# A change to a kernel

A Trainium2 kernel in raw Bass. Each change is traced through the code before it is run; then its result is given, and at the end why.

## The kernel

This version passes the check below. Parts that the changes do not touch are left out, as marked.

~~~python
import itertools
from contextlib import ExitStack
import numpy as np
import concourse.bass as bass
from concourse import mybir
P = 128
ALU = mybir.AluOpType
ACT = mybir.ActivationFunctionType
AX = mybir.AxisListType
F32 = mybir.dt.float32
BF16 = mybir.dt.bfloat16
I32 = mybir.dt.int32
# ... lines 13 to 33 left out
    core = Core()
    core.nc, core.ctx = nc, ctx
    core.B, core.S, core.D = x_in.shape
    def sb(name, shape, dt=F32):
        return ctx.enter_context(nc.sbuf_tensor(name, shape, dt))
    core.x = sb("x", [P, core.B, core.S])
    core.mod = sb("mod", [P, LAYERS, 6, core.B])
    core.ident = sb("ident", [P, P])
    core.mean_w = sb("mean_w", [P, P])
    core.center_w = sb("center_w", [P, P])
    core.eps = sb("eps", [P, 1])
    core.bf_raw = sb("bf_raw", [P, 2, 4, P])
    return core
def stage_load(core, T):
    nc, B, S = core.nc, core.B, core.S
    TT = B * S // P
    with ExitStack() as ctx:
        sg = Signals(nc, ctx, "ld")
# ... lines 52 to 85 left out
        def _(pool):
            pool.memset(core.ident[:, :], 0.0).then_inc(sg["zero"], 1)
# ... lines 88 to 90 left out
            pool.affine_select(out=core.ident[:, :], in_=core.ident[:, :], compare_op=ALU.not_equal, fill=1.0,
                               base=0, pattern=[[-1, P]], channel_multiplier=1).then_inc(sg["ident"], 1)
            pool.wait_ge(sg["ident"], 1)
            pool.wait_ge(sg["const"], 2)
            pool.tensor_tensor(core.center_w[:, :], core.ident[:, :], core.mean_w[:, :], ALU.subtract).then_inc(sg["const"], 1)
        @block.tensor
        def _(pe):
            pe.wait_ge(sg["ident"], 1)
            pe.wait_ge(sg["c_in"], 16 * LAYERS)
            pe.transpose(ps_c[:, :], c_rows[:, :], core.ident[0:LAYERS * B, 0:LAYERS * B]).then_inc(sg["c_turned"], 1)
# ... lines 101 to 115 left out
        def _(dve):
# ... lines 117 to 132 left out
            nc.vector.tensor_copy(graw[:, :, 1, :], mods[:, :, GATE_B, :]).then_inc(sg["gate"], 1)
            dve.wait_ge(sg["gate"], 1)
# ... lines 135 to 137 left out
            nc.vector.tensor_scalar(gsign[:, :, :, :], graw[:, :, :, :], 0.0, 2.0, ALU.is_ge, ALU.mult).then_inc(sg["gate"], 1)
            dve.wait_ge(sg["gate"], 2)
            nc.vector.tensor_scalar(gsign[:, :, :, :], gsign[:, :, :, :], -1.0, None, ALU.add).then_inc(sg["gate"], 1)
            dve.wait_ge(sg["gate"], 3)
# ... lines 142 to 144 left out
def stage_store(core, out):
    nc, B, S = core.nc, core.B, core.S
    TT = B * S // P
    groups = TT // 4
    with ExitStack() as ctx:
        sg = Signals(nc, ctx, "st")
# ... lines 151 to 175 left out
def wait(eng, sem, value):
    if not isinstance(value, int) or value > 0:
        eng.wait_ge(sem, value)
# ... lines 179 to 188 left out
class AdaNorm:
    def __init__(self, core, ctx, sg, layer, shift, scale, buffers=None):
        nc = core.nc
        self.core, self.sg, self.layer, self.shift, self.scale = core, sg, layer, shift, scale
        self.items = core.B // 2
        W = self.W = 2 * core.S
# ... lines 195 to 202 left out
    def pe(self, pe, between=lambda n: None):
        sg, core = self.sg, self.core
        for n in range(self.items + 1):
            between(n)
            if n < self.items:
                if n >= 4:
                    pe.wait_ge(sg["ln_normed"], n - 3)
                pe.matmul(self.cen[:, n % 4, :], core.center_w[:, :], self.x_item(n), start=True, stop=True).then_inc(sg["ln_centered"], 1)
            if n >= 1:
                m = n - 1
                if m >= 2:
                    pe.wait_ge(sg["ln_log"], m - 1)
                pe.wait_ge(sg["ln_square"], m + 1)
                pe.matmul(self.var[:, m % 2, :], core.mean_w[:, :], self.sq[:, m % 2, :], start=True, stop=True).then_inc(sg["ln_var"], 1)
    def act(self, act):
        nc, sg, core = self.core.nc, self.sg, self.core
        act.preload_act_table_set(LOG_EXP)
        for n in range(self.items + 1):
# ... lines 221 to 225 left out
            if n >= 1:
                m = n - 1
                act.wait_ge(sg["ln_var"], m + 1)
                if m >= 4:
                    act.wait_ge(sg["ln_normed"], m - 3)
# ... lines 231 to 233 left out
    def dve(self, dve, between=lambda n: None):
        nc, sg, core = self.core.nc, self.sg, self.core
        between(0)
        for m in range(self.items):
            between(m + 1)
            dve.wait_ge(sg["ln_rstd"], m + 1)
            h = self.h[:, 2 * m:2 * m + 2, :].rearrange("p b s -> p (b s)")
            nc.vector.tensor_tensor(h, self.cen[:, m % 4, :], self.rstd[:, m % 4, :], ALU.mult).then_inc(sg["ln_normed"], 1)
            dve.wait_ge(sg["ln_normed"], m + 1)
            for b in (2 * m, 2 * m + 1):
                last = nc.vector.tensor_scalar(self.h[:, b, :], self.h[:, b, :], core.mod[:, self.layer, self.scale, b:b + 1],
                                               core.mod[:, self.layer, self.shift, b:b + 1], ALU.mult, ALU.add)
            last.then_inc(sg["h"], 1)
def add_residual(core, sg, dve, n, tmp, b, layer, gate):
    xb = core.x[:, bass.ds(b, 1), :].rearrange("p b s -> p (b s)")
    return core.nc.vector.scalar_tensor_tensor(out=xb, in0=tmp, scalar=core.mod[:, layer, gate, bass.ds(b, 1)],
                                               in1=xb, op0=ALU.mult, op1=ALU.add)
# ... lines 251 to 255 left out
class SmallHeads:
    H, DH = 16, 8
    def __init__(self, core, ctx, sg, name, causal, v_cols):
        nc, S = core.nc, core.S
        self.core, self.sg, self.causal, self.v_cols = core, sg, causal, v_cols
        def sb(n, shape, dt=F32):
            return ctx.enter_context(nc.sbuf_tensor(f"{name}_{n}", shape, dt))
        def psum(n, shape, dt=F32):
            return ctx.enter_context(nc.psum_tensor(f"{name}_{n}", shape, dt))
# ... lines 265 to 284 left out
    def pool_consts(self, pool):
        sg, nc = self.sg, self.core.nc
# ... lines 287 to 292 left out
        pool.tensor_copy(self.identb[:, :], self.core.ident[:, :]).then_inc(sg["mask"], 1)
    def pe(self, pe, n, j):
        sg, H = self.sg, self.H
        def scores(h):
            g, r = h // 4, 32 * (h % 4)
            wait(pe, sg["exp"], H * n + h - 2)
            for qt in range(2):
                ks = self.keys(qt)
                last = pe.matmul(self.ps_s[:, h % 3, qt, 0:ks], self.q[r:r + 8, j, g, qt * P:(qt + 1) * P],
                                 self.k[r:r + 8, j, g, 0:ks], start=True, stop=not self.causal, tile_position=(r, 0))
                if self.causal:
                    last = pe.matmul(self.ps_s[:, h % 3, qt, ks - P:ks], self.identb[:, :], self.mask[:, :],
                                     start=False, stop=True)
            last.then_inc(sg["scores"], 1)
        def turn(h):
            pe.wait_ge(sg["exp"], H * n + h + 1)
            wait(pe, sg["probT"], H * n + h - 1)
            for qt, kt in self.blocks:
                last = pe.transpose(self.ps_t[:, h % 2, kt, qt * P:(qt + 1) * P],
                                    self.prob[:, h % 3, qt, kt * P:(kt + 1) * P], self.core.ident[:, :])
            last.then_inc(sg["turned"], 1)
        def values(h):
            pe.wait_ge(sg["probT"], H * n + h + 1)
            if h == 0:
                wait(pe, sg["heads_out"], n)
            for qt in range(2):
                kts = [kt for a, kt in self.blocks if a == qt]
                for kt in kts:
                    last = pe.matmul(self.ps_o[:, qt, h, :], self.probT[:, h % 2, kt, qt * P:(qt + 1) * P],
                                     self.v_of(j, kt, h), start=(kt == kts[0]), stop=(kt == kts[-1]))
            last.then_inc(sg["values"], 1)
        for s in range(H + 3):
            if s < H:
                scores(s)
            if 2 <= s < H + 2:
                turn(s - 2)
            if s >= 3:
                values(s - 3)
    def dve(self, dve, n, j):
        nc, sg, H = self.core.nc, self.sg, self.H
        def copy(h):
            dve.wait_ge(sg["turned"], H * n + h + 1)
            wait(dve, sg["values"], H * n + h - 1)
            if self.causal:
                nc.vector.tensor_copy(self.probT[:, h % 2, 0, :], self.ps_t[:, h % 2, 0, :])
                nc.vector.tensor_copy(self.probT[:, h % 2, 1, P:2 * P], self.ps_t[:, h % 2, 1, P:2 * P]).then_inc(sg["probT"], 1)
            else:
                nc.vector.tensor_copy(self.probT[:, h % 2, :, :], self.ps_t[:, h % 2, :, :]).then_inc(sg["probT"], 1)
        for s in range(H + 2):
            if s < H:
                dve.wait_ge(sg["scores"], H * n + s + 1)
                if s == 0:
                    wait(dve, sg["exp"], H * (n - 1))
                if self.causal:
                    for qt in range(2):
                        last = nc.vector.tensor_reduce(self.nmax[:, j, s, qt:qt + 1], self.ps_s[:, s % 3, qt, 0:self.keys(qt)],
                                                       AX.X, ALU.max, negate=True)
                else:
                    last = nc.vector.tensor_reduce(self.nmax[:, j, s, :], self.ps_s[:, s % 3, :, :], AX.X, ALU.max, negate=True)
                last.then_inc(sg["max"], 1)
            if s >= 2:
                copy(s - 2)
    def act(self, act, n, j):
        nc, sg, H = self.core.nc, self.sg, self.H
# ... lines 357 to 367 left out
        nc, sg, H = self.core.nc, self.sg, self.H
# ... lines 369 to 377 left out
def shape_constants(T):
    f32 = np.float32
    out = {}
    S, DH, H = T["L0_attn_x"].shape[1], 8, 16
# ... lines 382 to 409 left out
    E = T["L2_ffn_router_w"].shape[1]
# ... lines 411 to 472 left out
def stage_binary_ffn(core, T):
    nc, B, S = core.nc, core.B, core.S
    H = T["L3_ffn_w1"].shape[0]
    HT = H // P
    W = 2 * S
    with ExitStack() as ctx:
        sg = Signals(nc, ctx, "bf")
        def sb(name, shape, dt=F32):
            return ctx.enter_context(nc.sbuf_tensor("bf_" + name, shape, dt))
        def psum(name, shape, dt=F32):
            return ctx.enter_context(nc.psum_tensor("bf_" + name, shape, dt))
        ps_w = psum("ps_w", [P, 2, HT, P])
        ln = AdaNorm(core, ctx, sg, 3, SHIFT_B, SCALE_B)
# ... lines 486 to 495 left out
        items = B // 2
# ... lines 497 to 503 left out
        def _(pe):
# ... lines 505 to 513 left out
            pe.wait_ge(sg["ln_normed"], items)
            pe.wait_ge(sg["h"], items)
# ... lines 516 to 577 left out
        self.nc, self.sg, self.name = core.nc, sg, name
# ... lines 579 to 587 left out
        nc, sg, name = self.nc, self.sg, self.name
# ... lines 589 to 594 left out
        sg, name = self.sg, self.name
# ... lines 596 to 600 left out
        nc, sg, name, shape = self.nc, self.sg, self.name, [P, self.blocks, 16]
# ... lines 602 to 638 left out
def stage_fp4_ffn(core, T):
    nc, B, S = core.nc, core.B, core.S
    I = T["L0_ffn_w_gate"].shape[0]
# ... lines 642 to 645 left out
    with ExitStack() as ctx:
        sg = Signals(nc, ctx, "fp")
        def sb(name, shape, dt=F32):
            return ctx.enter_context(nc.sbuf_tensor("fp_" + name, shape, dt))
        def psum(name, shape, dt=F32):
            return ctx.enter_context(nc.psum_tensor("fp_" + name, shape, dt))
        ln = AdaNorm(core, ctx, sg, 0, SHIFT_B, SCALE_B)
# ... lines 653 to 662 left out
        gate = sb("gate", [P, 2, I])
# ... lines 664 to 693 left out
        def _(pool):
# ... lines 695 to 697 left out
            def first():
# ... lines 699 to 706 left out
        def _(pe):
# ... lines 708 to 713 left out
            def turn_weights():
                pe.wait_ge(sg["qw_done"], 1)
                m = 0
                for k in range(2):
                    for t in range(IT):
                        wait(pe, sg["wT"], m - 1)
                        src = wraw[:, (k * IT + t) * DB:(k * IT + t + 1) * DB, :].rearrange(flat)
                        pe.transpose((ps_t, ps_o)[m % 2][:, 0:P], src, core.ident[:, :]).then_inc(sg["w_turned"], 1)
                        m += 1
                for t in range(IT):
                    pe.wait_ge(sg["wT"], m - 1)
                    pe.transpose((ps_t, ps_o)[m % 2][0:rows[t], 0:P], down[:, t * P:t * P + rows[t]], core.ident[:, :]).then_inc(sg["w_turned"], 1)
                    m += 1
                pe.wait_ge(sg["wT"], m)
            def project(n):
# ... lines 729 to 739 left out
                last.then_inc(sg["up"], 1)
# ... lines 741 to 752 left out
            def first():
                ln.pe(pe)
                pe.wait_ge(sg["ln_normed"], B // 2)
# ... lines 756 to 769 left out
        def _(act):
            def fixed(n, j):
                wait(act, sg["h_turned"], n - 1)
                act.copy(h_fixed[:, j, :], ln.h[:, bass.ds(n, 1), :].rearrange("p b s -> p (b s)")).then_inc(sg["h_fixed"], 1)
            def tokens(n):
                act.wait_ge(sg["h_turned"], n + 1)
                wait(act, sg["qx_done"], n)
                act.copy(h_tok[:, :, :].rearrange(flat), ps_a[:, 0:S]).then_inc(sg["h_tok"], 1)
                qx.act(act, n, h_tok[:, :, :], sg["h_tok"])
            def weights():
                m = 0
                for k in range(2):
                    for t in range(IT):
                        act.wait_ge(sg["w_turned"], m + 1)
                        act.copy(wgu[:, k, t * P:t * P + rows[t]], (ps_t, ps_o)[m % 2][:, 0:rows[t]]).then_inc(sg["wT"], 1)
                        m += 1
                for t in range(IT):
                    act.wait_ge(sg["w_turned"], m + 1)
                    act.copy(wd[0:rows[t], t, :], (ps_t, ps_o)[m % 2][0:rows[t], 0:P]).then_inc(sg["wT"], 1)
                    m += 1
            def gates(n):
                act.wait_ge(sg["qx_taken"], n + 1)
                wait(act, sg["up"], n)
                act.copy(hqT[:, :, :].rearrange(flat), ps_b[:, 0:S]).then_inc(sg["hqT"], 1)
                act.wait_ge(sg["up"], n + 1)
                wait(act, sg["hid"], n)
                nc.scalar.activation(gate[:, :, :], ps_g[:, :, 0:I], ACT.Silu).then_inc(sg["silu"], 1)
            def hidden_turned(n, tiles=range(IT)):
                wait(act, sg["out"], n)
                for t in tiles:
                    act.wait_ge(sg["qh_taken"], IT * n + t + 1)
                    act.copy(hidT[0:rows[t], t, :], ps_t[0:rows[t], 0:S]).then_inc(sg["hidT"], 1)
            def first():
# ... lines 803 to 828 left out
        def _(dve):
# ... lines 830 to 832 left out
            def hidden(n):
                dve.wait_ge(sg["silu"], n + 1)
                wait(dve, sg["qh_sign"], n)
                nc.vector.tensor_tensor(hid[:, :, :], gate[:, :, :], ps_u[:, :, 0:I], ALU.mult).then_inc(sg["hid"], 1)
# ... lines 837 to 845 left out
            def first():
# ... lines 847 to 870 left out
def stage_gqa_attention(core, T):
    nc, B, S = core.nc, core.B, core.S
    H, DH, R, K, TOP = 16, 8, 4, 32, 16
    PAIRS, GROUPS = H // 2 * B, H // R * B
    ITEM = H // 2
    SLOTS = ITEM * (B + 4)
    with ExitStack() as ctx:
        sg = Signals(nc, ctx, "gq")
        def sb(name, shape, dt=F32):
            return ctx.enter_context(nc.sbuf_tensor("gq_" + name, shape, dt))
        def psum(name, shape, dt=F32):
            return ctx.enter_context(nc.psum_tensor("gq_" + name, shape, dt))
        ln = AdaNorm(core, ctx, sg, 2, SHIFT_A, SCALE_A)
# ... lines 884 to 911 left out
        LOADS = 9
        block = ctx.enter_context(nc.Block())
        @block.sync
        def _(sp):
# ... lines 916 to 921 left out
            sp.dma_start(bv[:, :], T["L2_attn_bv"].rearrange("(a n) -> a n", a=1).to_broadcast([P, 32])).then_inc(sg["w_in"], 16)
# ... lines 923 to 926 left out
        def _(pool):
# ... lines 928 to 935 left out
            pool.wait_ge(sg["w_in"], 16 * LOADS)
# ... lines 937 to 959 left out
        def _(pe):
            ln.pe(pe)
            pe.wait_ge(sg["ln_normed"], B // 2)
            pe.wait_ge(sg["h"], B // 2)
            pe.wait_ge(sg["w_in"], 16 * LOADS)
# ... lines 965 to 1032 left out
            def turn_out(G):
                pe.wait_ge(sg["o_sb"], G + 1)
                pe.wait_ge(sg["q_shifted"], min(G + 4, GROUPS))
# ... lines 1036 to 1049 left out
            for slot in range(SLOTS):
# ... lines 1051 to 1068 left out
                first, second = due(slot, 3, 1, PAIRS), due(slot, 8, 1, PAIRS)
# ... lines 1070 to 1077 left out
        def _(act):
            ln.act(act)
            act.wait_ge(sg["w_in"], 16 * LOADS)
# ... lines 1081 to 1096 left out
            def out_copy(G):
# ... lines 1098 to 1100 left out
                act.copy(o_sb[:, G % 2, :], ps_o[:, 0, :]).then_inc(sg["o_sb"], 1)
            def feat(n):
# ... lines 1103 to 1105 left out
                act.copy(o_feat[:, n % 2, :], ps_i[:, 0, :]).then_inc(sg["o_feat"], 1)
# ... lines 1107 to 1124 left out
        def _(dve):
            ln.dve(dve)
            dve.wait_ge(sg["w_in"], 16 * LOADS)
# ... lines 1128 to 1145 left out
            def maxima(p):
                G = p // 2
                dve.wait_ge(sg["scores"], 2 * (p + 1))
                if p % 2 == 0 and G >= 2:
                    dve.wait_ge(sg["max_turned"], G - 1)
                if p >= 1:
                    dve.wait_ge(sg["row_max"], 4 * p)
                for side in range(2):
                    c = 32 * (2 * (p % 2) + side) + TOP
                    for qt in range(2):
                        last = nc.vector.tensor_tensor_reduce(
                            out=masked[:, side, qt, P * (1 - qt):S], in0=ps_s[:, side, qt, 0:P * (qt + 1)], in1=mask[:, P * (1 - qt):S],
                            scale=1.0, scalar=-3e38, op0=ALU.add, op1=ALU.max,
                            accum_out=nmax[:, G % 2, qt, c:c + 1]).then_inc(sg["row_max"], 1)
# ... lines 1160 to 1193 left out
def stage_diff_attention(core, T):
    nc, B, S = core.nc, core.B, core.S
    H, DH, R, K = 16, 8, 4, 32
    PAIRS, GROUPS = H // 2 * B, H // R * B
    ITEM = H // 2
    SLOTS = ITEM * (B + 4)
    with ExitStack() as ctx:
        sg = Signals(nc, ctx, "df")
        def sb(name, shape, dt=F32):
            return ctx.enter_context(nc.sbuf_tensor("df_" + name, shape, dt))
        def psum(name, shape, dt=F32):
            return ctx.enter_context(nc.psum_tensor("df_" + name, shape, dt))
        ln = AdaNorm(core, ctx, sg, 1, SHIFT_A, SCALE_A)
# ... lines 1207 to 1236 left out
        LOADS = 8
        block = ctx.enter_context(nc.Block())
        @block.sync
        def _(sp):
# ... lines 1241 to 1244 left out
            sp.dma_start(bv[:, :], T["L1_attn_bv"].rearrange("(a n) -> a n", a=1).to_broadcast([P, P])).then_inc(sg["w_in"], 16)
# ... lines 1246 to 1255 left out
        def _(pe):
            ln.pe(pe)
            pe.wait_ge(sg["ln_normed"], B // 2)
            pe.wait_ge(sg["h"], B // 2)
            pe.wait_ge(sg["w_in"], 16 * LOADS)
# ... lines 1261 to 1320 left out
            def turn_out(G):
                pe.wait_ge(sg["o_sb"], G + 1)
                pe.wait_ge(sg["q_shifted"], min(G + 4, GROUPS))
# ... lines 1324 to 1344 left out
            for slot in range(SLOTS):
# ... lines 1346 to 1352 left out
                if (G := due(slot, 11, 2, GROUPS)) is not None:
                    weigh(G)
                if (G := due(slot, 13, 2, GROUPS)) is not None:
# ... lines 1356 to 1364 left out
                first, second = due(slot, 3, 1, PAIRS), due(slot, 8, 1, PAIRS)
                for half in range(2):
                    for side in range(2):
                        if first is not None:
                            scores(first, side, half)
# ... lines 1370 to 1373 left out
        def _(act):
# ... lines 1375 to 1377 left out
            act.wait_ge(sg["w_in"], 16 * LOADS)
# ... lines 1379 to 1396 left out
            def out_copy(G):
# ... lines 1398 to 1400 left out
                act.copy(o_sb[:, G % 2, :], ps_o[:, 0, :]).then_inc(sg["o_sb"], 1)
# ... lines 1402 to 1420 left out
            for slot in range(SLOTS):
# ... lines 1422 to 1424 left out
                if (G := due(slot, 12, 2, GROUPS)) is not None:
# ... lines 1426 to 1437 left out
        def _(dve):
            dve.wait_ge(sg["w_in"], 16 * LOADS)
# ... lines 1440 to 1468 left out
            def maxima(p):
                G = p // 2
                dve.wait_ge(sg["scores"], 2 * (p + 1))
                if p % 2 == 0 and G >= 2:
                    dve.wait_ge(sg["max_turned"], G - 1)
                for side in range(2):
                    last = nc.vector.tensor_reduce(nmax[:, G % 2, :, 32 * (2 * (p % 2) + side) + DH], ps_s[:, side, :, :], AX.X,
                                                   ALU.max, negate=True)
                last.then_inc(sg["max"], 1)
# ... lines 1478 to 1481 left out
            def normalise(G):
# ... lines 1483 to 1489 left out
                for t in range(2):
                    last = nc.vector.tensor_tensor(o_tok[:, n % 2, t, 32 * g:32 * g + 32].rearrange("p (r d) -> p r d", r=R),
                                                   turned[:, t, :, 0:DH],
                                                   recip[:, G % 2, t, :].rearrange("p (r a) -> p r a", a=1).to_broadcast([P, R, DH]), ALU.mult)
# ... lines 1494 to 1510 left out
            for slot in range(SLOTS):
# ... lines 1512 to 1516 left out
                if (G := due(slot, 6, 2, GROUPS)) is not None:
                    shift(G)
                if (G := due(slot, 13, 2, GROUPS)) is not None:
# ... lines 1520 to 1526 left out
                if (p := due(slot, 3, 1, PAIRS)) is not None:
                    maxima(p)
def stage_causal_attention(core, T):
    nc, B, S = core.nc, core.B, core.S
    OT = T["L3_attn_w_q"].shape[0] // P
    INV = float(OT * P) ** -0.5
    with ExitStack() as ctx:
        sg = Signals(nc, ctx, "ca")
        def sb(name, shape, dt=F32):
            return ctx.enter_context(nc.sbuf_tensor("ca_" + name, shape, dt))
        def psum(name, shape, dt=F32):
            return ctx.enter_context(nc.psum_tensor("ca_" + name, shape, dt))
        ln = AdaNorm(core, ctx, sg, 3, SHIFT_A, SCALE_A)
# ... lines 1540 to 1589 left out
        def _(pe):
# ... lines 1591 to 1596 left out
            pe.wait_ge(sg["ln_normed"], B // 2)
# ... lines 1598 to 1602 left out
            def scores(n, j):
                pe.wait_ge(sg["q"], n + 1)
                for t in range(2):
                    last = pe.transpose(ps_m[:, j, 0, t * P:(t + 1) * P], h_fixed[:, j, t * P:(t + 1) * P], core.ident[:, :])
# ... lines 1607 to 1611 left out
            def turn(n, j):
                pe.wait_ge(sg["normed"], n + 1)
                wait(pe, sg["probT"], n - 1)
                for m in range(3):
                    last = pe.transpose(ps_t[:, j, m, :], prob[:, j, m, :], core.ident[:, :])
# ... lines 1617 to 1640 left out
        def _(act):
            ln.act(act)
            def queries(n, j):
                act.wait_ge(sg["queries"], n + 1)
                wait(act, sg["scores"], n - 1)
                act.copy(q[:, j, :], ps_m[:, j, 1, :]).then_inc(sg["q"], 1)
            def tokens(n, j):
                act.wait_ge(sg["h_turned"], n + 1)
                wait(act, sg["mixed"], n - 1)
                act.copy(h_tok[:, j, :, :].rearrange("p a b -> p (a b)"), ps_m[:, j, 0, :]).then_inc(sg["h_tok"], 1)
# ... lines 1651 to 1655 left out
            def turned(n, j):
                act.wait_ge(sg["turned"], n + 1)
                wait(act, sg["mixed"], n - 1)
                act.copy(probT[:, j, :, :], ps_t[:, j, 0:3, :]).then_inc(sg["probT"], 1)
            def mixed(n, j):
                act.wait_ge(sg["mixed"], n + 1)
                wait(act, sg["out"], n - 1)
                act.copy(mix[:, j, :], ps_c[:, j, 0, :]).then_inc(sg["mix"], 1)
# ... lines 1664 to 1676 left out
        def _(dve):
# ... lines 1678 to 1682 left out
            def maxima(n, j):
                dve.wait_ge(sg["scores"], n + 1)
                wait(dve, sg["turned"], n - 1)
                nc.vector.scalar_tensor_tensor(out=prob[:, j, :, :].rearrange("p a b -> p (a b)"),
                                               in0=ps_s[:, j, 0:3, :].rearrange("p a b -> p (a b)"), scalar=INV,
                                               in1=mask[:, :, :].rearrange("p a b -> p (a b)"), op0=ALU.mult,
                                               op1=ALU.add).then_inc(sg["masked"], 1)
                dve.wait_ge(sg["masked"], n + 1)
                wait(dve, sg["exp"], n - 1)
                nc.vector.tensor_reduce(nmax[:, j, 0:1], prob[:, j, 0, :], AX.X, ALU.max, negate=True)
                nc.vector.tensor_reduce(nmax[:, j, 1:2], prob[:, j, 1:3, :].rearrange("p a b -> p (a b)"), AX.X, ALU.max,
                                        negate=True).then_inc(sg["max"], 1)
# ... lines 1695 to 1705 left out
            def step(k, j):
                if live(k - SCORE):
                    maxima(k - SCORE, 1 - j)
# ... lines 1709 to 1713 left out
def stage_local_transformer(core, T):
    nc, B, S = core.nc, core.B, core.S
# ... lines 1716 to 1723 left out
    with ExitStack() as ctx:
        sg = Signals(nc, ctx, "lt")
        def sb(name, shape, dt=F32):
            return ctx.enter_context(nc.sbuf_tensor("lt_" + name, shape, dt))
        def psum(name, shape, dt=F32):
            return ctx.enter_context(nc.psum_tensor("lt_" + name, shape, dt))
        z = sb("z", [P, 2, WINDOWS, 8, WIN])
        parts = z[:, :, :, :, :].rearrange("p a w i q -> p (a w i q)").rearrange("p (k w) -> p k w", k=8)
        ln = AdaNorm(core, ctx, sg, 1, SHIFT_B, SCALE_B, [parts[:, 0:2, :], parts[:, 2:6, :]])
# ... lines 1733 to 1770 left out
        ps = psum("ps", [P, 4, 2 * 512])
        X0, X1, X2, X3 = (ps[:, i, :] for i in range(4))
# ... lines 1773 to 1803 left out
        def _(sp):
# ... lines 1805 to 1816 left out
            def front_weights(l):
# ... lines 1818 to 1820 left out
                sp.dma_start(scales[:, :, :, :].rearrange("p a b d -> p (a b d)"),
                             T["L1_scales"][one, :].to_broadcast([P, 4 * DH])).then_inc(sg["front_in"], 16)
# ... lines 1823 to 1881 left out
        def _(pool):
# ... lines 1883 to 1890 left out
            def ident_at(r):
                return core.ident[r:r + WIN, r:r + WIN].rearrange("p (w i) -> p w i", w=1)
            for r in range(0, P, WIN):
                first, last = (0, 1) if r % 64 else (1, 4)
                pool.tensor_copy(place[r:r + WIN, WIN * first:WIN * last].rearrange("p (w i) -> p w i", i=WIN),
                                 ident_at(r).to_broadcast([WIN, last - first, WIN])).then_inc(sg["zeros"], 1)
            pool.wait_ge(sg["zeros"], 10)
            for t in range(2):
                pool.tensor_copy(mask[:, t, :, :], maskf[:, t, :, :].to_broadcast([P, H // 2, 2 * WIN])).then_inc(sg["zeros"], 1)
# ... lines 1900 to 1904 left out
            def unit_length(m, u):
                pool.wait_ge(sg["added"], 4 * m.n + u + 1)
                pool.wait_ge(sg["rnorm"], 4 * m.n + u + 1)
                pool.tensor_tensor(qk[:, u, :, :], qk[:, u, :, :], rnorm[:, u, :, :].to_broadcast([P, H, DH]),
                                   ALU.mult).then_inc(sg["qk"], 1)
            def normalize(m, t):
                pool.wait_ge(sg["recip"], 2 * m.n + t + 1)
                pool.tensor_tensor(prob[:, t, :, :], prob[:, t, :, :], total[:, t, :, :].to_broadcast([P, H, 2 * WIN]),
# ... lines 1913 to 1928 left out
        def _(pe):
# ... lines 1930 to 1933 left out
            pe.wait_ge(sg["ln_normed"], B // 2)
# ... lines 1935 to 1947 left out
            def turn_qk(m, u, to):
                pe.wait_ge(sg["qk"], 4 * m.n + u + 1)
                for g in range(H // 2):
                    last = pe.transpose(to[:, P * g:P * g + P], qk[:, u, 2 * g:2 * g + 2, :].rearrange("p a b -> p (a b)"), core.ident[:, :])
# ... lines 1952 to 1967 left out
            def turn_x(m, to):
                for i, w in enumerate(EARLY):
                    last = pe.transpose(to[:, P * i:P * i + P], xs[:, m.j, WIN * w:WIN * w + P], core.ident[:, :])
                last.then_inc(sg["x_turned"], 1)
            def turn_p(m, t, to):
                pe.wait_ge(sg["prob"], 2 * m.n + t + 1)
                for i in range(H // 2):
                    last = pe.transpose(to[:, P * i:P * i + P], prob[:, t, 2 * i:2 * i + 2, :].rearrange("p a c -> p (a c)"), core.ident[:, :])
                last.then_inc(sg["p_turned"], 1)
            def weigh(m, i, to):
                t, pair = i // 2, i % 2
                for w in (2 * pair, 2 * pair + 1):
                    for k in range(2):
                        r, c = 64 * k, 512 * k + 256 * (w % 2)
                        copy, i_w = window(4 * t + w, k)
                        last = pe.matmul(to[:, c:c + 256], xw[r:r + 64, copy, i_w, :],
# ... lines 1984 to 1999 left out
            def up(n, k, to):
                for t in range(FT):
                    c = FF * (1 - k) + P * t
                    last = pe.matmul(to[0:frows[t], S * t:S * t + S], w_1[:, c:c + frows[t]], xn[:, :], start=True, stop=True)
                last.then_inc(sg["f_up"], 1)
# ... lines 2005 to 2009 left out
            def body(back, front, layer_ends=False):
# ... lines 2011 to 2057 left out
                if n:
# ... lines 2059 to 2062 left out
                    up(n, 0, X3)
# ... lines 2064 to 2067 left out
                if n:
                    up(n, 1, X1)
# ... lines 2070 to 2101 left out
        def _(act):
# ... lines 2103 to 2120 left out
            def turned_qk(m, u, src):
# ... lines 2122 to 2125 left out
                act.copy(dst, src.rearrange("p (g s) -> p g s", s=P)).then_inc(sg["qkT"], 1)
# ... lines 2127 to 2129 left out
            def turned_p(m, t, src):
                act.wait_ge(sg["p_turned"], 2 * m.n + t + 1)
                act.wait_ge(sg["z_made"], 8 * m.n + 4 * t - 4)
                act.copy(probT[:, t, :, :].rearrange("p i q -> p (i q)"), src).then_inc(sg["pT"], 1)
            def turned_x(m):
# ... lines 2135 to 2137 left out
                act.copy(xw[:, 0, :, :].rearrange("p w d -> p (w d)"), X3[:, 0:4 * P]).then_inc(sg["xw"], 1)
            def weighed(n, i, src):
# ... lines 2140 to 2142 left out
                act.copy(dst, src.rearrange("p (k c) -> p k c", k=2)).then_inc(sg["z"], 1)
# ... lines 2144 to 2203 left out
            def next_layer(l, back, front):
                body(back, front)
                for k in range(2):
                    act.wait_ge(sg["fold_made"], 2 * (l + 1))
                    act.copy(fold[:, k, :, :].rearrange("p g n -> p (g n)"), (X1, X3)[k]).then_inc(sg["folded"], 1)
# ... lines 2209 to 2213 left out
        def _(dve):
# ... lines 2215 to 2220 left out
            def rotate(m, u):
# ... lines 2222 to 2226 left out
                nc.vector.tensor_tensor(qk[:, u, :, :], src, table[:, t, a, 0, :, :].to_broadcast([P, H, DH]), ALU.mult)
                dve.wait_ge(sg["added"], 4 * m.n + u - 1)
                for k in range(2):
                    last = nc.vector.tensor_tensor(rot[:, u % 2, :, HD * k:HD * k + HD], src[:, :, HD * (1 - k):HD * (1 - k) + HD],
                                                   table[:, t, a, 1, :, HD * k:HD * k + HD].to_broadcast([P, H, HD]), ALU.mult)
# ... lines 2232 to 2236 left out
            def softmax(m, t, src):
# ... lines 2238 to 2242 left out
                nc.vector.tensor_tensor(prob[:, t, :, :], s, nmax[:, t, :, :].to_broadcast([P, H, 2 * WIN]), ALU.subtract).then_inc(sg["s_read"], 1)
# ... lines 2244 to 2333 left out
def stage_mamba(core, T):
    nc, B, S = core.nc, core.B, core.S
    C2 = T["L0_attn_conv_b"].shape[0]
    CT = C2 // P
    R = T["L0_attn_W_dt"].shape[0]
# ... lines 2339 to 2344 left out
    with ExitStack() as ctx:
        sg = Signals(nc, ctx, "mb")
        def sb(name, shape, dt=F32):
            return ctx.enter_context(nc.sbuf_tensor("mb_" + name, shape, dt))
        def psum(name, shape, dt=F32):
            return ctx.enter_context(nc.psum_tensor("mb_" + name, shape, dt))
        ln = AdaNorm(core, ctx, sg, 0, SHIFT_A, SCALE_A)
        w_in = sb("w_in", [P, 4, P])
# ... lines 2353 to 2386 left out
        LOADS = 19
# ... lines 2388 to 2391 left out
        def run(eng, ahead, here, phase, back, early):
            def item(n, j, more=True, early_too=True):
                first = isinstance(n, int) and n == 0
                for g in range(G):
# ... lines 2396 to 2400 left out
                    if not first:
# ... lines 2402 to 2419 left out
        def _(sp):
# ... lines 2421 to 2443 left out
            def phase(n, j, g):
                if g == 4:
# ... lines 2446 to 2454 left out
                    for name, low, high in (("b_soon", 0, SOON), ("b_late", SOON, N)):
                        sp.dma_start(bs[:, j, 0, low:high, :].rearrange("p n s -> p (n s)"),
                                     rows[j:j + 1, S * low:S * high].to_broadcast([P, S * (high - low)])).then_inc(sg[name], 16)
            run(sp, idle, idle, phase, idle, idle)
        @block.gpsimd
        def _(pool):
# ... lines 2461 to 2464 left out
            pool.wait_ge(sg["w_in"], 16 * LOADS)
            for t in range(CT):
                for k in range(TAPS):
                    pool.tensor_tensor(taps[:, k, t, :], core.ident[:, :], kern[:, k, t:t + 1].to_broadcast([P, P]), ALU.mult)
                last = pool.tensor_tensor(skip[:, t, :], core.ident[:, :], cols[:, 2, t:t + 1].to_broadcast([P, P]), ALU.mult)
            last.then_inc(sg["diagonals"], 1)
            pool.tensor_copy(sel[:, :], staged).then_inc(sg["sel"], 1)
            def ahead(n, j, g):
# ... lines 2473 to 2477 left out
                pool.tensor_tensor(drive[:, g % 2, :, :, :], u[:, j, :, :, :].to_broadcast([P, CT, 2, S]),
                                   bs[:, j, :, 2 * g:2 * g + 2, :].to_broadcast([P, CT, 2, S]), ALU.mult).then_inc(sg["drive"], 1)
# ... lines 2480 to 2510 left out
        def _(pe):
            ln.pe(pe)
            pe.wait_ge(sg["ln_normed"], B // 2)
            pe.wait_ge(sg["h"], B // 2)
            pe.wait_ge(sg["w_in"], 16 * LOADS)
# ... lines 2516 to 2524 left out
            def summed(n, j, g):
# ... lines 2526 to 2528 left out
                for k in range(2):
                    last = pe.matmul(ps_y[:, :], core.ident[:, :], read[:, g % 2, :, k, :], start=(g == 0 and k == 0),
# ... lines 2531 to 2591 left out
        def _(act):
            ln.act(act)
            act.wait_ge(sg["w_in"], 16 * LOADS)
# ... lines 2595 to 2655 left out
        def _(dve):
            ln.dve(dve)
            dve.wait_ge(sg["ln_normed"], B // 2)
            nc.vector.memset(decay[:, :, :, :, :], 0.0).then_inc(sg["first_zero"], 1)
            dve.wait_ge(sg["w_in"], 16 * LOADS)
            dve.wait_ge(sg["A_exp"], 1)
            nc.vector.tensor_scalar(A[:, :, :], A[:, :, :], -1.0, None, ALU.mult).then_inc(sg["A"], 1)
            def here(n, j, g):
# ... lines 2664 to 2673 left out
                nc.vector.tensor_tensor(read[:, g % 2, :, :, :], state[:, g % 2, :, :, :],
                                        ps_n[:, :, :, :].to_broadcast([P, CT, 2, S]), ALU.mult).then_inc(sg["read"], 1)
# ... lines 2676 to 2688 left out
def stage_moe(core, T):
    nc, B, S = core.nc, core.B, core.S
    E = T["L2_ffn_router_w"].shape[1]
    PAIRS = E // 2 + 1
    GATED = PAIRS - 1
    W = 2 * S
    GROUPS = 4
    with ExitStack() as ctx:
        sg = Signals(nc, ctx, "mo")
        def sb(name, shape, dt=F32):
# ... lines 2699 to 2704 stand in the diff
        TT = EACH * W // P
        wr = sb("wr", [P, E])
        br = sb("br", [P, 1, E])
        rank = sb("rank", [P, 1, E])
        w13 = sb("w13", [P, 2, PAIRS, P])
        w2 = sb("w2", [P, PAIRS, P])
        gatesT = sb("gatesT", [E, items, W])
        gate_b = sb("gate_b", [P, 3, GATED, W])
        rows = nc.dram_tensor("mo_rows", [items, E * W], F32).ap()
        logit = sb("logit", [P, GROUPS, TT, E])
        rest = sb("rest", [P, GROUPS, TT, E])
        cand = sb("cand", [P, GROUPS, TT, E])
        best = sb("best", [P, GROUPS, 2, TT, E])
        top = sb("top", [P, GROUPS, 2, TT, 1])
        ctop = sb("ctop", [P, GROUPS, TT, 1])
        gate = sb("gate", [P, GROUPS, TT, E])
# ... lines 2721 to 2731 stand in the diff
            item = (q + 3) // PAIRS
            return (item, item + 1) if (q + 3) % PAIRS == 0 and item % EACH == 0 and EACH <= item < items else ()
# ... lines 2734 to 2742 stand in the diff
                sp.wait_ge(sg["gateT"], i + 1)
                sp.dma_start(rows[i:i + 1, :].rearrange("a (x w) -> (a x) w", x=E), gatesT[:, i, :]).then_inc(sg["rows"], 16)
                sp.wait_ge(sg["rows"], 16 * (i + 1))
                if i >= 3:
                    sp.wait_ge(sg["hid"], GATED * (i - 2))
                for k in range(2):
                    sp.dma_start(gate_b[64 * k:64 * k + 64, i % 3, :, :].rearrange("p e w -> p (e w)"),
# ... lines 2750 to 2775 stand in the diff
                if q >= 2:
                    pe.wait_ge(sg["ungated"], q - 1)
                for k in range(2):
                    last = pe.matmul(ps_h[:, q % 2, k, :], w13[:, k, weights(q), :], ln.h[:, 2 * i:2 * i + 2, :].rearrange("p b s -> p (b s)"),
                                     start=True, stop=True)
                last.then_inc(sg["up"], 1)
            def down(q):
                i, e = divmod(q, PAIRS)
                if e == 0:
                    pe.wait_ge(sg["ungated"], q + 1)
                    if i >= 2:
                        pe.wait_ge(sg["added"], i - 1)
# ... lines 2788 to 2801 stand in the diff
                if q + 2 < STEPS:
                    up(q + 2)
                down(q)
        @block.scalar
        def _(act):
            ln.act(act)
            def exps(g):
                act.wait_ge(sg["shifted"], g + 1)
# ... lines 2810 to 2816 stand in the diff
                    act.wait_ge(sg["ungated"], q - 1)
                nc.scalar.activation(act1[:, q % 2, :], ps_h[:, q % 2, 0, :], ACT.Silu).then_inc(sg["silu"], 1)
            exps(0)
            for i in range(EACH):
                turned(i)
            for g in range(1, GROUPS):
                exps(g)
            act.preload_act_table_set(SILU)
            silu(0)
            silu(1)
            for q in range(STEPS):
                for i in turns(q):
                    turned(i)
                if q + 2 < STEPS:
# ... lines 2831 to 2841 stand in the diff
                dve.wait_ge(sg["top"], g + 1)
                nc.vector.tensor_tensor(gate[:, g, :, :], logit[:, g, :, :], top[:, g, 0, :, :].to_broadcast([P, TT, E]),
                                        ALU.subtract).then_inc(sg["shifted"], 1)
            def choose(g):
                steps = 14
                made = 0
                def done(ins):
                    nonlocal made
                    made += 1
                    ins.then_inc(sg["route"], 1)
                    return steps * g + made
                def after(value):
                    dve.wait_ge(sg["route"], value)
                for k, src in enumerate((logit, rest)):
                    if k == 1:
                        after(done(nc.vector.tensor_reduce(top[:, g, 1, :, 0], src[:, g, :, :], AX.X, ALU.max)))
                        yield
                    after(done(nc.vector.tensor_tensor(cand[:, g, :, :], src[:, g, :, :], top[:, g, k, :, :].to_broadcast([P, TT, E]), ALU.is_equal)))
                    yield
                    after(done(nc.vector.tensor_tensor(cand[:, g, :, :], cand[:, g, :, :], rank[:, :, :].to_broadcast([P, TT, E]), ALU.mult)))
                    yield
                    after(done(nc.vector.tensor_reduce(ctop[:, g, :, 0], cand[:, g, :, :], AX.X, ALU.max)))
                    yield
                    after(done(nc.vector.tensor_tensor(best[:, g, k, :, :], cand[:, g, :, :], ctop[:, g, :, :].to_broadcast([P, TT, E]), ALU.is_equal)))
                    yield
                    if k == 0:
                        after(done(nc.vector.scalar_tensor_tensor(out=rest[:, g, :, :].rearrange("p t e -> p (t e)"),
                                                                  in0=best[:, g, 0, :, :].rearrange("p t e -> p (t e)"), scalar=-1e30,
                                                                  in1=logit[:, g, :, :].rearrange("p t e -> p (t e)"), op0=ALU.mult, op1=ALU.add)))
                        yield
                after(done(nc.vector.tensor_tensor(best[:, g, 0, :, :], best[:, g, 0, :, :], best[:, g, 1, :, :], ALU.add)))
                yield
                dve.wait_ge(sg["route_exp"], g + 1)
                after(done(nc.vector.tensor_tensor(gate[:, g, :, :], gate[:, g, :, :], best[:, g, 0, :, :], ALU.mult)))
                yield
                after(done(nc.vector.tensor_reduce(gsum[:, g, :, 0], gate[:, g, :, :], AX.X, ALU.add)))
                yield
                after(done(nc.vector.reciprocal(gsum[:, g, :, :], gsum[:, g, :, :])))
                yield
                nc.vector.tensor_tensor(gate[:, g, :, :], gate[:, g, :, :], gsum[:, g, :, :].to_broadcast([P, TT, E]), ALU.mult).then_inc(sg["gate"], 1)
            def residual(i):
                dve.wait_ge(sg["down"], PAIRS * (i + 1))
                for k in range(2):
                    last = add_residual(core, sg, dve, i, ps_d[:, i % 2, k * S:(k + 1) * S], 2 * i + k, 2, GATE_B)
                last.then_inc(sg["added"], 1)
            def hidden(q):
                i, e = divmod(q, PAIRS)
                dve.wait_ge(sg["silu"], q + 1)
                if q >= 3:
                    dve.wait_ge(sg["down"], q - 2)
                nc.vector.tensor_tensor(hid[:, q % 3, :], act1[:, q % 2, :], ps_h[:, q % 2, 1, :], ALU.mult).then_inc(sg["ungated"], 1)
                if e > 0:
# ... lines 2894 to 2901 stand in the diff
            choices = itertools.chain(*(choose(g) for g in range(1, GROUPS)))
            for q in range(STEPS):
                hidden(q)
                if q % PAIRS == 1 and q > PAIRS:
                    residual(q // PAIRS - 1)
                for _ in range(3):
                    next(choices, None)
            residual(items - 1)
STAGES = (stage_mamba, stage_fp4_ffn, stage_diff_attention, stage_local_transformer,
# ... lines 2911 to 2913 left out
        core = open_core(nc, ctx, T["L0_attn_x"])
# ... lines 2915 to 2918 left out
def kernel(**inputs):
# ... lines 2920 to 2922 left out
    arrays, T = {}, {}
    given = {name: np.ascontiguousarray(a) for name, a in inputs.items()}
    for name, a in {**given, **shape_constants(given)}.items():
        arrays[f"in_{name}"] = a
        T[name] = nc.dram_tensor(f"in_{name}", a.shape, mybir.dt.from_np(a.dtype), kind="ExternalInput").ap()
# ... lines 2928 to 2932 left out
~~~

## The check

Each version is built for the chip and then run in the instruction-level simulator with its race detector on. The run must end, and the outputs must be finite and agree with the reference within bounds. A version can fail by a data race, a semaphore race, a deadlock, NaN or inf, wrong values, a read of memory that it has not written, or a refusal by the build. The simulator fills memory that was never written with NaN and refuses most reads of bytes that still belong to an earlier tile. The race detector takes semaphore waits and drains, with what follows from them, as order. Queue order serves between TensorE's matmuls and transposes, except in the row-tile case below; on another engine it does not order a compute instruction's write after an earlier compute instruction's read, whatever the distance. It also counts as data races, when nothing orders them, two engines on one PSUM bank and 32-partition quadrant, reads included; two matmuls from different row tiles of one tiling mode into one bank and quadrant; and two Pool instructions in which different Q7 cores both read or both write the same 16 partitions, the cores being counted from each operand's start partition. A wait on an engine's compute instruction covers its earlier compute instructions. Most reads of SBUF or PSUM bytes last written under another tensor's name are refused, padding included.

## Change 1, to the kernel above

~~~diff
--- before.py
+++ after.py
@@ -2699,6 +2699,7 @@
             return ctx.enter_context(nc.sbuf_tensor("mo_" + name, shape, dt))
         def psum(name, shape, dt=F32):
             return ctx.enter_context(nc.psum_tensor("mo_" + name, shape, dt))
+        ps_r = psum("ps_r", [P, 2, W])
         ln = AdaNorm(core, ctx, sg, 2, SHIFT_B, SCALE_B)
         items = B // 2
         EACH = items // GROUPS
@@ -2721,11 +2722,12 @@
         gsum = sb("gsum", [P, GROUPS, TT, 1])
         act1 = sb("act1", [P, 2, W])
         hid = sb("hid", [P, 3, W])
-        ps_r = psum("ps_r", [P, 2, W])
         ps_d = psum("ps_d", [P, 2, W])
         ps_h = psum("ps_h", [P, 2, 2, W])
         STEPS = PAIRS * items
-        LOADS = 5
+        ROUTER_LOADS, LOADS = 3, 2
+        def logits_of(g):
+            return ps_r[:, 0, g * TT * E:(g + 1) * TT * E]
         def weights(q):
             return (q % PAIRS - 1) % PAIRS
         def turns(q):
@@ -2734,9 +2736,9 @@
         block = ctx.enter_context(nc.Block())
         @block.sync
         def _(sp):
-            sp.dma_start(wr[:, :], T["L2_ffn_router_w"]).then_inc(sg["w_in"], 16)
-            sp.dma_start(br[:, 0, :], T["L2_ffn_router_b"].rearrange("(a n) -> a n", a=1).to_broadcast([P, E])).then_inc(sg["w_in"], 16)
-            sp.dma_start(rank[:, 0, :], T["moe_rank"]).then_inc(sg["w_in"], 16)
+            sp.dma_start(wr[:, :], T["L2_ffn_router_w"]).then_inc(sg["router_in"], 16)
+            sp.dma_start(br[:, 0, :], T["L2_ffn_router_b"].rearrange("(a n) -> a n", a=1).to_broadcast([P, E])).then_inc(sg["router_in"], 16)
+            sp.dma_start(rank[:, 0, :], T["moe_rank"]).then_inc(sg["router_in"], 16)
             sp.dma_start(w13[:, :, :, :], T["L2_w13"]).then_inc(sg["w_in"], 16)
             sp.dma_start(w2[:, :, :], T["L2_w2"]).then_inc(sg["w_in"], 16)
             for i in range(items):
@@ -2750,26 +2752,19 @@
                                  rows[i:i + 1, k * GATED * W:(k + 1) * GATED * W].to_broadcast([64, GATED * W])).then_inc(sg[f"gates{i % 3}"], 16)
         @block.tensor
         def _(pe):
-            ln.pe(pe)
-            pe.wait_ge(sg["ln_normed"], items)
-            pe.wait_ge(sg["w_in"], 16 * LOADS)
-            pe.wait_ge(sg["h"], items)
             def logits(g):
-                if g >= 2:
-                    pe.wait_ge(sg["logit_read"], g - 1)
-                    pe.wait_ge(sg["gateT"], g - 1)
+                pe.wait_ge(sg["router_in"], 16 * ROUTER_LOADS)
+                pe.wait_ge(sg["h"], EACH * (g + 1))
                 for t in range(TT):
                     c = g * TT + t
-                    last = pe.matmul(ps_r[:, g % 2, t * E:(t + 1) * E], ln.h[:, c // 2, P * (c % 2):P * (c % 2) + P], wr[:, :],
+                    last = pe.matmul(logits_of(g)[:, t * E:(t + 1) * E], ln.h[:, c // 2, P * (c % 2):P * (c % 2) + P], wr[:, :],
                                      start=True, stop=True)
                 last.then_inc(sg["logits"], 1)
             def turn(i):
                 pe.wait_ge(sg["gate"], i // EACH + 1)
-                pe.wait_ge(sg["logit_read"], 2 if i < EACH else GROUPS)
-                if i >= 2:
-                    pe.wait_ge(sg["gateT"], i - 1)
+                wait(pe, sg["gateT"], i)
                 for t in range(W // P):
-                    last = pe.transpose(ps_r[0:E, i % 2, t * P:(t + 1) * P], gate[:, i // EACH, (i % EACH) * (W // P) + t, :], core.ident[:, :])
+                    last = pe.transpose(ps_r[0:E, 1, t * P:(t + 1) * P], gate[:, i // EACH, (i % EACH) * (W // P) + t, :], core.ident[:, :])
                 last.then_inc(sg["gate_turned"], 1)
             def up(q):
                 i = q // PAIRS
@@ -2788,14 +2783,19 @@
                 else:
                     pe.wait_ge(sg["hid"], GATED * i + e)
                 pe.matmul(ps_d[:, i % 2, :], w2[:, weights(q), :], hid[:, q % 3, :], start=(e == 0), stop=(e == PAIRS - 1)).then_inc(sg["down"], 1)
-            logits(0)
-            logits(1)
+            def first_logits(n):
+                if n == items - 2:
+                    logits(0)
+            ln.pe(pe, first_logits)
+            pe.wait_ge(sg["logit_read"], 1)
+            for g in range(1, GROUPS):
+                logits(g)
+            pe.wait_ge(sg["ln_normed"], items)
+            pe.wait_ge(sg["w_in"], 16 * LOADS)
+            up(0)
+            up(1)
             for i in range(EACH):
                 turn(i)
-            logits(2)
-            logits(3)
-            up(0)
-            up(1)
             for q in range(STEPS):
                 for i in turns(q):
                     turn(i)
@@ -2810,7 +2810,7 @@
                 nc.scalar.activation(gate[:, g, :, :], gate[:, g, :, :], ACT.Exp).then_inc(sg["route_exp"], 1)
             def turned(i):
                 act.wait_ge(sg["gate_turned"], i + 1)
-                act.copy(gatesT[:, i, :], ps_r[0:E, i % 2, :]).then_inc(sg["gateT"], 1)
+                act.copy(gatesT[:, i, :], ps_r[0:E, 1, :]).then_inc(sg["gateT"], 1)
             def silu(q):
                 act.wait_ge(sg["up"], q + 1)
                 if q >= 2:
@@ -2831,11 +2831,10 @@
                     silu(q + 2)
         @block.vector
         def _(dve):
-            ln.dve(dve)
-            dve.wait_ge(sg["w_in"], 16 * LOADS)
             def maxima(g):
-                dve.wait_ge(sg["logits"], g + 1)
-                ps = ps_r[:, g % 2, 0:TT * E].rearrange("p (t e) -> p t e", e=E)
+                dve.wait_ge(sg["logits"], 1 if g == 0 else GROUPS)
+                dve.wait_ge(sg["router_in"], 16 * ROUTER_LOADS)
+                ps = logits_of(g).rearrange("p (t e) -> p t e", e=E)
                 nc.vector.tensor_tensor(logit[:, g, :, :], ps, br[:, :, :].to_broadcast([P, TT, E]), ALU.add).then_inc(sg["logit_read"], 1)
                 dve.wait_ge(sg["logit_read"], g + 1)
                 nc.vector.tensor_reduce(top[:, g, 0, :, 0], logit[:, g, :, :], AX.X, ALU.max).then_inc(sg["top"], 1)
@@ -2894,8 +2893,15 @@
                     dve.wait_ge(sg["ungated"], q + 1)
                     dve.wait_ge(sg[f"gates{i % 3}"], 32 * (i // 3 + 1))
                     nc.vector.tensor_tensor(hid[:, q % 3, :], hid[:, q % 3, :], gate_b[:, i % 3, weights(q), :], ALU.mult).then_inc(sg["hid"], 1)
-            maxima(0)
-            for _ in choose(0):
+            first = choose(0)
+            def first_choices(n):
+                if n == items - 2:
+                    maxima(0)
+                if n > items - 2:
+                    for _ in range(4):
+                        next(first)
+            ln.dve(dve, first_choices)
+            for _ in first:
                 pass
             for g in range(1, GROUPS):
                 maxima(g)
~~~

### Trace

1. Hunks in order.
 - `ps_r` [P, 2, W] is allocated before `AdaNorm` instead of after `hid`.
 - `LOADS = 5` becomes `ROUTER_LOADS, LOADS = 3, 2`. `logits_of(g)` puts every group in `ps_r[:, 0]`.
 - The `wr`, `br` and `rank` DMAs increment `router_in`; `w13` and `w2` keep `w_in`.
 - PE `logits` and `turn` get new waits and banks.
 - PE order: `logits(0)` in a hook of `ln.pe`, then `logits(1..3)`, `up(0)`, `up(1)`, and the first turns.
 - ACT `turned` reads `ps_r[0:E, 1, :]`.
 - DVE `maxima` gets new waits. `maxima(0)` and eight steps of `choose(0)` run in a hook of `ln.dve`.

2. Sizes. `turns` yields `(item, item + 1)` at multiples of `EACH`, which suits EACH = 2, items = 8, B = 16. Two 128-token tiles per sequence give S = 256 and W = 512, so one W of fp32 is 2 KiB, one bank. TT = 2·512/128 = 8.

3. PSUM space. `cen[:, n % 4, :]` takes four banks and `var[:, m % 2, :]` two. With `ps_r` that is 8192 + 4096 + 4096 = 16384 bytes, exactly the 16 KiB per partition. Can `ps_d` and `ps_h`, 4096 + 8192 bytes, follow? The old layout held 16 KiB of `ps_r`, `ps_d` and `ps_h` after `ln` was built, so `ln`'s PSUM must be given back in its constructor, whose lines are left out. The new later pair is 12 KiB beside the 4 KiB of `ps_r`. It fits, and now aliases `cen` and `var`, while `ps_r` does not.

4. Logit columns. Group 3 ends at column 4·8·E = 32E of bank 0, so E up to 16 fits 512. E is not printed. For E = 8 the last slice is 192:256. An E above 16 would not fit the bank; nothing printed establishes one.

5. SBUF under the hook: can `logit`, `top` and `cand` overlap AdaNorm's `sq` or `rstd` while the norm runs? In the old version `wr` and its neighbours were DMA-loaded from block start, concurrent with `ln`, with no wait, in the same region allocated after `ln`. The `buffers=` argument of the local stage also indicates that the default buffers are held. The constructor lines are unseen, but a released `sq` would have been overwritten by those loads already.

6. Hook deadlock? PE calls `between(6)` before centering item 6. By then centers 0..5 and variances 0..4 are issued. `logits(0)` waits `router_in` ≥ 48 and `h` ≥ 2. DVE calls `between(6)` before m = 5, having finished h for m = 0..4, so `h` reaches 5. ACT can supply rstd 0..4 because its `ln_var` waits need at most 5. `maxima(0)` then waits `logits` ≥ 1, which PE gives with h at 2. PE's later center 6 needs `ln_normed` ≥ 3 and center 7 needs 4, both already reached. There is no cycle.

7. Rows read by `logits(0)`: c = 0..7 reads `ln.h[:, c // 2]`, b = 0..3, which are items 0 and 1. `last.then_inc(sg["h"], 1)` follows both batches of an item, so `h` ≥ 2 covers them. For g = 3 the wait is h ≥ 8 and b = 12..15, the whole rest.

8. Bank 0 between PE and DVE. DVE reads group 0 after `logits` ≥ 1; PE meanwhile works in `cen` and `var`. Before group 1 PE has `pe.wait_ge(sg["logit_read"], 1)`, so that read has finished. DVE reads groups 1..3 only at `GROUPS` = 4, after all PE writes there. Each logits matmul has `start=True, stop=True` on its own columns; the Trainium skill's PSUM page says a first matmul clears bits and not data, so earlier groups' values survive, and no open accumulation shares the bank.

9. Generator. `between(7)` and `between(8)` take four steps each. `choose` yields five times for k = 0, five for k = 1, once for the sum, and only then waits `route_exp`. Eight steps stay before that wait. `route` values run 1..14 in unchanged order, each with its own wait. `rank` and `br` are covered by the `router_in` wait in `maxima`. After `ln.dve` the remainder waits `route_exp` ≥ 1, given by ACT's `exps(0)` after `ln.act`, whose `shifted` came from `maxima(0)`.

10. After the norm, PE issues `logits(1..3)`, waits `ln_normed` ≥ 8 and `w_in` ≥ 32, then `up(0)` and `up(1)` write `ps_h` over old `cen`/`var` bytes. Have all readers left? DVE's `cen` read is what increments `ln_normed`. DVE waited `ln_rstd`, so ACT's reads that feed rstd precede it. `h` ≥ 8 was already waited by `logits(3)`, covering the rows `up` reads. `up` overwrites before `silu` reads, so names are right.

11. Bank 1 between PE and ACT. `turn(0)` skips its zero wait. `turn(1)` waits `gateT` ≥ 1, after ACT read bank 1 for item 0. `turn(7)` waits 7. `turned(i)` waits `gate_turned` ≥ i + 1. Bank 1 holds no logits, so the removed `logit_read` wait has nothing left to guard.

12. The tighter single buffer: could PE in `turn(i + 1)` wait on an ACT that needs PE? With E = 8, PAIRS = 5, the first pair falls at q = 7 with items 2 and 3. ACT's `turned(2)` follows `silu(8)`. That needs `up(8)`, issued at PE step 6, and `ungated` ≥ 7, from `hidden(6)`, which waits `down` ≥ 4, i.e. through `down(3)`. The preceding residual at q = 6 needs `down` ≥ 5, through `down(4)`. All were issued before step 7. Gate products of steps 5 and 6 use item 1, whose `gateT` reached 2 long before. DVE finishes gate group 1 by step 4 at three choices per step. The last pair, items 6 and 7 at q = 27, has the same distances.

13. First turns: PE in `turn(0)` needs `gate` ≥ 1, which needs DVE and ACT only. ACT does `exps(0)`, `turned(0)`, `turned(1)`, then `exps(1..3)`; DVE meanwhile has its four logits. `up(0)` and `up(1)` have no wait that depends on those.

14. Semaphores. `router_in` totals 48 and `w_in` 32, and each wait is for the full count, so partial DMA increments cannot satisfy it. `Signals` already serves computed names such as `gates{i % 3}`, so a new key is ordinary.

15. Forecast: no fault follows from the printed lines. The riskiest access is PE writing groups 1..3 into the bank DVE reads for group 0, closed by `pe.wait_ge(sg["logit_read"], 1)` and, the other way, by the wait for `GROUPS`. The remaining doubts are E and the unseen constructor. A pass is expected.

Verdict before the run: it passes the check (chance of passing: 88 in 100).

### Result

The version passed the check.

## Why change 1 passed

A near version failed with a data race:

~~~text
PsumBankConflict: PSUM bank conflict (core 0): PE WRITE(mo_ps_r) and the earlier DVE READ(mo_ps_r) both use PSUM bank 0, partitions 0-31, and nothing orders them: the earlier instruction is DVE instruction #6081 and engine PE is only synchronized with DVE instructions through #6077.
Prior Instruction I-30573 : DVE TensorTensor wait:S[mo_router_in]>=48 out=[dt.float32@mo_logit_set:[[256, 128], [1, 64]]] in=[dt.float32@mo_ps_r_set:[[1024, 128], [1, 64]], dt.float32@mo_br_set:[[8, 128], [0, 8], [1, 8]]] op=AluOpType.add  update:S[mo_logit_read]++1
[cut]
~~~

From that version to this one:

~~~diff
--- before.py
+++ after.py
@@ -2788,4 +2788,5 @@
                     logits(0)
             ln.pe(pe, first_logits)
+            pe.wait_ge(sg["logit_read"], 1)
             for g in range(1, GROUPS):
                 logits(g)
@@ -2832,5 +2833,5 @@
         def _(dve):
             def maxima(g):
-                dve.wait_ge(sg["logits"], g + 1)
+                dve.wait_ge(sg["logits"], 1 if g == 0 else GROUPS)
                 dve.wait_ge(sg["router_in"], 16 * ROUTER_LOADS)
                 ps = logits_of(g).rearrange("p (t e) -> p t e", e=E)
~~~

The weak place is PSUM bank 0. `logits_of(g)` puts all four groups in `ps_r[:, 0]`, so PE writes later groups into the bank from which DVE reads group 0. Disjoint columns do not help: the Trainium skill's PSUM page makes bank × quadrant the unit of collision, and the check counts it as a data race.

Two lines keep the accesses apart. `pe.wait_ge(sg["logit_read"], 1)` holds `logits(1)` until the group 0 add is done. `dve.wait_ge(sg["logits"], 1 if g == 0 else GROUPS)` holds the other DVE reads until all four groups are written.

The near version lacked the first and waited `g + 1` in the second. Its message names a PE write and an earlier DVE add reading `mo_ps_r` in bank 0, partitions 0-31. The add is #6081, while PE is synchronized only through #6077.

The pair is likely `logits(1)` against `maxima(0)`. `logits(1)` waits `h` ≥ 4, the last operation of item 3. Item 4 has three DVE operations, and `maxima(0)` then begins with the add, which fits 6077 to 6081 if waits are not counted. The message prints no column offset. With `g + 1` alone, `maxima(1)` would likewise meet `logits(2)` (not run).

On a chip. No chip run of this version is shown, and a pass in the simulator leaves that open.

The trace in hindsight. The forecast was right, for the right cause: step 8 decided it, naming both lines that the near version lacked.

Step 12 has two false phrases. "The preceding residual at q = 6" is wrong: the loop calls `hidden(q)` first, so `residual(0)` follows `hidden(6)`. "Gate products of steps 5 and 6" is wrong: q = 5 has e = 0, and the product stands under `if e > 0:`, so only step 6 has one. Neither changes its result.

Steps 3, 5 and 10 rested partly on left-out AdaNorm lines, and step 2 on guessed sizes. The message's strides settle W = 512, TT = 8 and E = 8, closing step 4's doubt: the last slice is 192:256. The pass settles the aliasing doubts for the checker.

To carry over. When result groups of several matmuls are packed into one PSUM bank and another engine reads the first group early, check for a wait before each later write into that bank, and that each later read either waits for the last write or waits for its own group and is itself waited for before the next write, even where columns are disjoint.
